# A change to a kernel

A Trainium2 kernel in raw Bass. Each change is traced through the code before it is run; then its result is given, and at the end why.

## The inputs

From the reference program:

~~~python
kernel_name = 'mk_adaln_ffn_d2_seqx_r8_7aae25'
~~~

The reference program's inputs, by name, type and shape:

~~~text
x: float32 [32, 32, 512]
condB_codebook: float32 [32]
itok_B_0_23: int32 [32]
L0_cond_weight: float32 [512, 512]
L0_cond_scale_log: float32 [512, 4, 1]
L0_cond_lora_A: float32 [64, 512]
L0_cond_lora_B: float32 [512, 64]
L0_ffn_weight_q4: int32 [8192, 16]
L0_ffn_weight_scale: float32 [8192, 1]
L0_ffn_bias: float32 [512]
L1_cond_W: float32 [512, 512]
L1_cond_b: float32 [512]
L1_cond_lora_As: float32 [32, 512, 16]
L1_cond_lora_Bs: float32 [32, 16, 512]
L1_ffn_W_gate: float16 [1792, 512]
L1_ffn_W_up: float16 [1792, 512]
L1_ffn_W_down: float16 [512, 1792]
~~~

## The kernel

This version passes the check below. Parts that the changes do not touch are left out, as marked.

~~~python
from contextlib import ExitStack
import concourse.bass as bass
from concourse import mybir
F32 = mybir.dt.float32
F32R = mybir.dt.float32r
F16 = mybir.dt.float16
BF16 = mybir.dt.bfloat16
I32 = mybir.dt.int32
ALU = mybir.AluOpType
ACT = mybir.ActivationFunctionType
AX_X = mybir.AxisListType.X
P = 128
T = 1024
D = 512
KT = D // P
NH = 2
N = T // NH
CODES = 32
CG = 4
RANK0 = 64
LORA0 = 32.0 / 64.0
GRP = 32
WARM_START = 10
R1 = 16
LORA1 = 32.0 / 16.0
SLOTS = 32
B = 32
TB = T // B
GB = P // R1
NG = B // GB
TG = GB * TB
M = 1792
MT = M // P
C_ID = 0
C_BM = C_ID + P
C_TRI = C_BM + TG
C_IOTA = C_TRI + CODES
C_N = C_IOTA + CODES
DELTA_ORDER = (0, 3, 1, 2)
FIRST = ((0, 0), (1, 0), (0, 1), (0, 3), (1, 1), (0, 2), (1, 3), (1, 2))
FIRST_OF_0 = 6
def build_program(nc, a, out):
    ctx = ExitStack()
    with ctx:
        def sb(name, shape, dt, stack=ctx):
            return stack.enter_context(nc.sbuf_tensor(name, shape, dt))
        def sem(name):
            return ctx.enter_context(nc.semaphore(name))
        con = sb("con", [P, C_N], F32)
        ones = sb("ones", [CODES, P], F32)
        codes_in = sb("codes_in", [P, CODES], F32)
        half = sb("half", [P, CODES], F32)
        code = sb("code", [P, CODES], F32)
        absc = sb("absc", [P, CODES], F32)
        peak = sb("peak", [P, 1], F32)
        rpeak = sb("rpeak", [P, 1], F32)
        step = sb("step", [P, CODES], F32)
        bound = sb("bound", [P, CODES + 1], F32)
        fresh = sb("fresh", [P, CODES], F32)
        fbound = sb("fbound", [P, CODES], F32)
        pick = sb("pick", [CODES, 3, CODES], F32)
        rank = sb("rank", [CODES, 1], F32)
        step_c = sb("step_c", [CODES, 1], F32)
        bound_c = sb("bound_c", [CODES, 1], F32)
        place = sb("place", [CODES, 2 * CODES], F32)
        jump = sb("jump", [P, 2 * CODES], F32)
        jump_hi = sb("jump_hi", [P, CODES], F32R)
        jump_lo = sb("jump_lo", [P, CODES], F32)
        njump = sb("njump", [P, 1], I32)
# ... lines 70 to 72 left out
        scale = sb("scale", [P, KT * CG], F32)
        rscale = sb("rscale", [P, KT * CG], F32)
# ... lines 75 to 87 left out
        def zone(name, size, *uses):
            got = []
            for use in uses:
                with ExitStack() as part:
                    got.append([sb(n, s, d, part) for n, s, d in use])
            sb(name, [P, size], F32)
            return got
# ... lines 95 to 103 left out
        (w0, q, w2t, dsb), (w01,), (wc_hi, wc_lo, wd_raw), (gu_w, d_w) = zone(
            "zone_l0", 4 * KT * D,
            [("w0", [P, KT, D], F32), ("q", [P, KT, D], F32), ("w2t", [P, KT, D], F32), ("dsb", [P, KT, D], F32)],
            [("w01", [P, KT, D], F32)],
            [("wc_hi", [P, KT, D], F32R), ("wc_lo", [P, KT, D], F32R), ("wd_raw", [P, MT, D], F16)],
            [("gu_w", [P, 2, 2, KT, P], F32R), ("d_w", [P, 2, D], F32R)])
        (lora_a, lora_b, idle, _, q4, s2, lev), (x_hi, x_lo), (c_hi, c_lo) = zone(
            "zone_x", 2 * KT * T,
            [("lora_a", [RANK0, D], F32), ("lora_b", [RANK0, D], F32), ("idle", [P, N], BF16),
             ("beside_x_hi", [P, KT * T - 2 * D - N // 2], F32),
             ("q4", [P, 2, D], I32), ("s2", [P, 2, D], F32), ("lev", [P, KT, D], I32)],
            [("x_hi", [P, KT, T], F32R), ("x_lo", [P, KT, T], F32R)],
            [("c_hi", [P, KT, T], F32R), ("c_lo", [P, KT, T], F32R)])
        ((w1_raw, ad_raw, bd_raw, ad_t), (x1_hi, x1_lo), (h, h_hi, h_lo, gact)) = zone(
            "zone_x1", 2 * KT * T,
            [("w1_raw", [P, KT, D], F32), ("ad_raw", [P, NG, D], F32), ("bd_raw", [P, NG, D], F32),
             ("ad_t", [P, KT, D], F32)],
            [("x1_hi", [P, KT, T], F32R), ("x1_lo", [P, KT, T], F32R)],
            [("h", [P, 2, N], F32), ("h_hi", [P, 2, N], F32R), ("h_lo", [P, 2, N], F32R),
             ("gact", [P, 2, N], F32)])
        bank = [ctx.enter_context(nc.psum_tensor(f"bank{i}", [P, N], F32)) for i in range(8)]
        acc, delta, wc = bank[0:4], bank[4:8], bank[4:8]
        codes_in_ready, con_in, slog_in, lora_in, q4_in, s2_in = (sem(n) for n in (
            "codes_in_ready", "con_in", "slog_in", "lora_in", "q4_in", "s2_in"))
# ... lines 128 to 144 left out
        def _(sp):
            sp.dma_start(codes_in[:, :], a["codebook"].to_broadcast([P, CODES])).then_inc(codes_in_ready, 16)
            sp.dma_start(lora_b[:, :], a["lora_b"]).then_inc(lora_in, 16)
            sp.dma_start(w0[:, 0, :], a["w0"][0]).then_inc(w0_in[0], 16)
            sp.dma_start(con[:, :], a["con"]).then_inc(con_in, 16)
            for t in DELTA_ORDER[1:]:
                sp.dma_start(w0[:, t, :], a["w0"][t]).then_inc(w0_in[t], 16)
            for g in range(NG):
                sp.wait_ge(ad_in[g], 16)
            sp.dma_start(q4[:, :, :], a["q4"].rearrange("(w p) n -> p w n", p=P)).then_inc(q4_in, 16)
            for w in range(2):
                src = a["s2"][w * 8:(w + 1) * 8, :].unsqueeze(1).to_broadcast([8, 16, D])
                sp.dma_start(s2[:, w, :], src).then_inc(s2_in, 16)
            for k in range(KT):
                sp.dma_start(x[:, k, :], a["x"][k * P:(k + 1) * P, :]).then_inc(x_in[k], 16)
            sp.dma_start(w1_raw[:, :, :], a["w1"].rearrange("(k p) n -> p k n", p=P)).then_inc(w1_in, 16)
            sp.dma_start(bias0[:, :], a["bias0"]).then_inc(bias_in, 16)
            sp.dma_start(bias1[:, :], a["bias1"]).then_inc(bias_in, 16)
            for g in range(NG):
                sp.wait_ge(bd_in[g], 16)
            sp.dma_start(wg_raw[:, :, :], a["wg"].rearrange("(k p) m -> p k m", p=P)).then_inc(gate_up_in, 16)
            sp.dma_start(wu_raw[:, :, :], a["wu"].rearrange("(k p) m -> p k m", p=P)).then_inc(gate_up_in, 16)
            sp.wait_ge(s["wc_done"], KT)
            sp.dma_start(wd_raw[:, :, :], a["wd"].rearrange("(t p) n -> p t n", p=P)).then_inc(down_in, 16)
            for i in range(NH * KT):
                n, m = i // KT, i % KT
                sp.wait_ge(s["out_made"], i + 1)
                sp.dma_start(out[m * P:(m + 1) * P, n * N:(n + 1) * N], x[:, m, n * N:(n + 1) * N]).then_inc(stored, 16)
            sp.wait_ge(stored, 16 * NH * KT)
        @block.gpsimd
        def _(pool):
            pool.wait_ge(slot_in, 16)
            pool.tensor_scalar(row16[:, :], slot[:, 0:NG], float(R1), 0.0, ALU.mult, ALU.add).then_inc(s["row_made"], 1)
            pool.wait_ge(s["row_made"], 1)
            pool.tensor_tensor(row[:, :], row16[:, :], slot[:, NG:NG + 1].to_broadcast([P, NG]), ALU.add
                               ).then_inc(s["row_made"], 1)
            pool.wait_ge(s["row_made"], 2)
            for g in range(NG):
                pool.indirect_dma_start(ad_raw[:, g, :], None, a["lora1_a"],
                                        bass.IndirectOffsetOnAxis(ap=row[:, g:g + 1], axis=0)).then_inc(ad_in[g], 16)
            for i, t in enumerate((3, 2)):
                pool.wait_ge(w0_in[t], 16)
                pool.wait_ge(s["dsb_made"], DELTA_ORDER.index(t) + 1)
                pool.tensor_tensor(q[:, t, :], w0[:, t, :], dsb[:, t, :], ALU.add).then_inc(s["q_sum"], 1)
                pool.wait_ge(s["q_sum"], i + 1)
                pool.wait_ge(s["rscale_made"], 1)
                q3 = q[:, t, :].rearrange("p (g n) -> p g n", g=CG)
                rs = rscale[:, t * CG:(t + 1) * CG].unsqueeze(2).to_broadcast([P, CG, P])
                pool.tensor_tensor(q3, q3, rs, ALU.mult).then_inc(s["q_made"], 1)
            pool.wait_ge(s2_in, 32)
            def w2t_low(t):
                pool.wait_ge(s["w2t_hi_made"], t)
                pool.tensor_tensor(w2t_lo[:, t - 1, :], w2t[:, t, :], w2t_hi[:, t - 1, :].bitcast(F32), ALU.subtract
                                   ).then_inc(s["w2t_lo_made"], 1)
            for t in range(KT):
                pool.wait_ge(s["levels"], t + 1)
                pool.tensor_scalar(w2t[:, t, :], lev[:, t, :], 2.0, -15.0, ALU.mult, ALU.add
                                   ).then_inc(s["levels_used"], 1)
                pool.wait_ge(s["levels_used"], t + 1)
                pool.tensor_tensor(w2t[:, t, :], w2t[:, t, :], s2[:, t // 2, :], ALU.mult).then_inc(s["w2t_made"], 1)
                if t > 1:
                    w2t_low(t - 1)
            w2t_low(KT - 1)
            for g in range(NG):
                pool.indirect_dma_start(bd_raw[:, g, :], None, a["lora1_b"],
                                        bass.IndirectOffsetOnAxis(ap=row[:, g:g + 1], axis=0)).then_inc(bd_in[g], 16)
            for k in range(KT):
                pool.wait_ge(s["w1_hi_made"], k + 1)
                pool.tensor_tensor(w1_lo[:, k, :], w1_raw[:, k, :], w1_hi[:, k, :].bitcast(F32), ALU.subtract
                                   ).then_inc(s["w1_lo_made"], 1)
            for g in range(NG):
                pool.wait_ge(s["bd_hi_made"], g + 1)
                pool.tensor_tensor(bd_lo[:, g, :], bd_raw[:, g, :], bd_hi[:, g, :].bitcast(F32), ALU.subtract
                                   ).then_inc(s["bd_lo_made"], 1)
        @block.scalar
        def _(act):
            act.dma_start(slot[:, :], a["slot"]).then_inc(slot_in, 16)
            act.dma_start(lora_a[:, :], a["lora_a"]).then_inc(lora_in, 16)
            act.dma_start(slog[:, :], a["slog"]).then_inc(slog_in, 16)
            act.wait_ge(s["ones_set"], 1)
            act.activation(spare[:, 0:1], ones[:, 0:1], ACT.Exp)
            act.wait_ge(slog_in, 16)
            act.activation(scale[:, :], slog[:, :], ACT.Exp).then_inc(s["scale_made"], 1)
            for i, t in enumerate(DELTA_ORDER):
                act.wait_ge(s["delta_made"], i + 1)
                act.activation(dsb[:, t, :], delta[t][:, :], ACT.Copy, scale=LORA0).then_inc(s["dsb_made"], 1)
            def diagonal(e, col, parity):
                if not (isinstance(e, int) and e < 2):
                    act.wait_ge(s["acc_used"], KT * (e - 1))
                for i, part in enumerate((jump, jump_lo)):
                    at = col + CODES if i == 0 else col
                    act.activation(diag[:, parity, i, :], con[:, C_ID:C_ID + P], ACT.Copy,
                                   scale=part[:, bass.ds(at, 1)]).then_inc(s["diag_made"], 1)
            act.wait_ge(con_in, 16)
            act.wait_ge(s["split_made"], 1)
            act.wait_ge(s["pairs_made"], 1)
            diagonal(0, 0, 0)
            diagonal(1, 1, 1)
            pairs = act.value_load(npairs[0:1, 0:1], min_val=1, max_val=CODES // 2 - 1)
            act.wait_ge(s["acc_used"], FIRST_OF_0)
            with act.Fori(0, pairs) as j:
                diagonal(2 * j + 2, 2 * j + 2, 0)
                diagonal(2 * j + 3, 2 * j + 3, 1)
            for k in range(KT):
                act.wait_ge(s["adt_psum"], k + 1)
                act.activation(ad_t[:, k, :], wc[k][:, :], ACT.Copy).then_inc(s["adt_made"], 1)
            def x_high(k):
                act.wait_ge(x_in[k], 16)
                act.activation(x_hi[:, k, :], x[:, k, :], ACT.Copy).then_inc(s["x_hi_made"], 1)
            act.wait_ge(s["acc_used"], KT * (2 * pairs + 2))
            for t in range(1, KT):
                act.wait_ge(s["w2t_made"], t + 1)
                act.activation(w2t_hi[:, t - 1, :], w2t[:, t, :], ACT.Copy).then_inc(s["w2t_hi_made"], 1)
                act.wait_ge(s["quant"], t + 1)
                act.activation(w01_hi[:, t - 1, :], w01[:, t, :], ACT.Copy).then_inc(s["w01_hi_made"], 1)
                act.wait_ge(s["delta_made"], KT)
                x_high(t - 1)
            x_high(KT - 1)
            for k in range(KT):
                act.wait_ge(s["wc_done"], k + 1)
                act.wait_ge(s["w01_lo_made"], KT - 1)
                act.activation(wc_hi[:, k, :], wc[k][:, :], ACT.Copy, scale=1.0 / 15.0).then_inc(s["wc_hi_made"], 1)
            act.wait_ge(w1_in, 16)
            for k in range(KT):
                act.activation(w1_hi[:, k, :], w1_raw[:, k, :], ACT.Copy).then_inc(s["w1_hi_made"], 1)
            for g in range(NG):
                act.wait_ge(bd_in[g], 16)
                act.activation(bd_hi[:, g, :], bd_raw[:, g, :], ACT.Copy).then_inc(s["bd_hi_made"], 1)
            for k in range(KT):
                act.wait_ge(s["adt_made"], k + 1)
                act.activation(ad_hi[:, k, :], ad_t[:, k, :], ACT.Copy).then_inc(s["ad_hi_made"], 1)
            act.activation(spare[:, 1:2], ones[:, 0:1], ACT.Silu)
            act.wait_ge(s["w1_lo_made"], KT)
            act.wait_ge(s["ad_lo_made"], KT)
            act.wait_ge(s["bd_lo_made"], NG)
            def x1_high(i):
                n, m = i // KT, i % KT
                act.wait_ge(s["x1_made"], i + 1)
                act.activation(x1_hi[:, m, n * N:(n + 1) * N], x[:, m, n * N:(n + 1) * N], ACT.Copy
                               ).then_inc(s["x1_hi_made"], 1)
            def low_high(n):
                act.wait_ge(s["ad_m_made"], n + 1)
                if n:
                    act.wait_ge(s["c_done"], KT)
                act.activation(ad_mhi[:, :], ad_m[:, :], ACT.Copy).then_inc(s["ad_mhi_made"], 1)
            def c_high(i):
                n, m = i // KT, i % KT
                act.wait_ge(s["c_done"], i + 1)
                act.activation(c_hi[:, m, n * N:(n + 1) * N], bank[KT * n + m][:, :], ACT.Identity,
                               bias=bias1[:, m:m + 1]).then_inc(s["c_hi_made"], 1)
# ... lines 295 to 301 left out
            act.wait_ge(gate_up_in, 32)
            def gate_weights(u, col, first=False):
                if not first:
                    act.wait_ge(s["gate_done"], u - 1)
                act.activation(gu_w[:, slot_of(u), 0, :, :], wg_raw[:, :, bass.ds(col, P)], ACT.Copy
                               ).then_inc(s["gu_w_made"], 1)
            def up_weights(u, col, first=False):
                if not first:
                    act.wait_ge(s["up_done"], u - 1)
                act.activation(gu_w[:, slot_of(u), 1, :, :], wu_raw[:, :, bass.ds(col, P)], ACT.Copy
                               ).then_inc(s["gu_w_made"], 1)
            def slot_of(u):
                return par[0]
            par = [0]
            for u in range(2):
                par[0] = u
                gate_weights(u, u * P, True)
                up_weights(u, u * P, True)
            for m in range(KT, 2 * KT):
                c_high(m)
            def hidden(u, col2, parity, more=True):
                par[0] = parity
                act.wait_ge(s["gate_done"], u + 1)
                if not (isinstance(u, int) and u < 2):
                    act.wait_ge(s["h_made"], u - 1)
                act.activation(gact[:, parity, :], bank[2 * parity][:, :], ACT.Silu).then_inc(s["gact_made"], 1)
                if more:
                    gate_weights(u + 2, col2)
                act.wait_ge(s["h_made"], u + 1)
                if not (isinstance(u, int) and u < 2):
                    act.wait_ge(s["down_done"], u - 1)
                act.activation(h_hi[:, parity, :], h[:, parity, :], ACT.Copy).then_inc(s["h_hi_made"], 1)
                if more:
                    up_weights(u + 2, col2)
            act.wait_ge(s["c_done"], 2 * KT)
            for n in range(NH):
                base = n * MT
                hidden(base, 2 * P, 0)
                hidden(base + 1, 3 * P, 1)
                with act.Fori(1, MT // 2 - 1) as i:
                    hidden(base + 2 * i, i * (2 * P) + 2 * P, 0)
                    hidden(base + 2 * i + 1, i * (2 * P) + 3 * P, 1)
                hidden(base + MT - 2, 0, 0, n == 0)
                hidden(base + MT - 1, P, 1, n == 0)
        @block.vector
        def _(dve):
            steps = [0]
            def link(ins):
                steps[0] += 1
                ins.then_inc(s["tiny"], 1)
                dve.wait_ge(s["tiny"], steps[0])
            dve.memset(idle[:, :], 0.0).then_inc(s["idle_set"], 1)
            dve.memset(ones[:, :], 1.0).then_inc(s["ones_set"], 1)
            dve.memset(bound[:, 0:1], -2.0)
            dve.memset(bound[:, CODES:CODES + 1], 2.0)
            dve.memset(step[:, CODES - 1:CODES], 0.0)
            link(dve.memset(fresh[:, CODES - 1:CODES], 0.0))
            dve.wait_ge(codes_in_ready, 16)
            link(dve.scalar_tensor_tensor(out=absc[:, :], in0=codes_in[:, :], scalar=-1.0, in1=codes_in[:, :],
                                          op0=ALU.mult, op1=ALU.max))
            link(dve.tensor_reduce(peak[:, :], absc[:, :], AX_X, ALU.max))
            link(dve.tensor_scalar(peak[:, :], peak[:, :], 1e-8, None, ALU.max))
            link(dve.reciprocal(rpeak[:, :], peak[:, :]))
            dve.tensor_scalar(code[:, :], codes_in[:, :], rpeak[:, 0:1], None, ALU.mult)
            link(dve.tensor_scalar(half[:, :], codes_in[:, :], rpeak[:, 0:1], 0.5, ALU.mult, ALU.mult))
            dve.tensor_tensor(step[:, 0:CODES - 1], code[:, 1:CODES], code[:, 0:CODES - 1], ALU.subtract)
            link(dve.tensor_tensor(bound[:, 1:CODES], half[:, 0:CODES - 1], half[:, 1:CODES], ALU.add))
            d = CODES // 4
            while d:
                mid = bound[:, d:CODES:2 * d]
                link(dve.tensor_tensor(mid, mid, bound[:, 0:CODES - d:2 * d], ALU.max))
                link(dve.tensor_tensor(mid, mid, bound[:, 2 * d:CODES + 1:2 * d], ALU.min))
                d //= 2
            link(dve.tensor_tensor(fresh[:, 0:CODES - 1], bound[:, 1:CODES], bound[:, 0:CODES - 1], ALU.is_gt))
            link(dve.tensor_reduce(peak[:, :], fresh[:, :], AX_X, ALU.add))
            dve.tensor_scalar(njump[:, :], peak[:, :], -1.0, 2.0, ALU.add, ALU.max)
            link(dve.tensor_tensor(fbound[:, :], bound[:, 1:CODES + 1], fresh[:, :], ALU.mult))
            dve.wait_ge(con_in, 16)
            for i, (col, src, mask) in enumerate(((rank, fresh, C_TRI), (step_c, step, C_ID), (bound_c, fbound, C_ID))):
                ins = dve.scalar_tensor_tensor(out=pick[:, i, :], in0=src[0:CODES, :], scalar=1.0,
                                               in1=con[0:CODES, mask:mask + CODES], op0=ALU.mult, op1=ALU.mult,
                                               accum_out=col[:, :])
            link(ins)
            iota = con[0:CODES, C_IOTA:C_IOTA + CODES]
            dve.tensor_scalar(place[:, 0:CODES], iota, rank[:, 0:1], bound_c[:, 0:1], ALU.is_equal, ALU.mult)
            dve.tensor_scalar(place[:, CODES:2 * CODES], iota, rank[:, 0:1], step_c[:, 0:1], ALU.is_equal,
                              ALU.mult).then_inc(s["place_made"], 1)
            dve.tensor_scalar(npairs[:, :], njump[:, :], 1, None, ALU.logical_shift_right).then_inc(s["pairs_made"], 1)
            dve.wait_ge(s["scale_made"], 1)
            dve.reciprocal(rscale[:, :], scale[:, :]).then_inc(s["rscale_made"], 1)
            def add_lora(t):
                dve.wait_ge(w0_in[t], 16)
                dve.wait_ge(s["dsb_made"], DELTA_ORDER.index(t) + 1)
                return dve.tensor_tensor(q[:, t, :], w0[:, t, :], dsb[:, t, :], ALU.add)
            def by_scale(t):
                rs = rscale[:, t * CG:(t + 1) * CG].unsqueeze(2).to_broadcast([P, CG, P])
                q3 = q[:, t, :].rearrange("p (g n) -> p g n", g=CG)
                return dve.tensor_tensor(q3, q3, rs, ALU.mult)
            link(add_lora(0))
            dve.wait_ge(s["jump_made"], 1)
            dve.tensor_copy(jump[:, :], bank[3][:, 0:2 * CODES]).then_inc(s["jump_read"], 1)
            dve.wait_ge(s["jump_read"], 1)
            dve.tensor_copy(jump_hi[:, :], jump[:, CODES:2 * CODES])
            dve.wait_ge(s["rscale_made"], 1)
            link(by_scale(0))
            dve.tensor_tensor(jump_lo[:, :], jump[:, CODES:2 * CODES], jump_hi[:, :].bitcast(F32), ALU.subtract
                              ).then_inc(s["split_made"], 1)
            for e, t in FIRST:
                if (e, t) == (0, 1):
                    link(add_lora(1))
                    link(by_scale(1))
                elif e == 0 and t > 1:
                    dve.wait_ge(s["q_made"], 4 - t)
                dve.tensor_scalar(above[:, e, t, :], q[:, t, :], jump[:, e:e + 1], None, ALU.is_gt
                                  ).then_inc(s["above_first"], 1)
            def compare(e, col, parity):
                dve.wait_ge(s["acc_used"], KT * (e - 1))
                for half_ in range(2):
                    two = slice(2 * half_, 2 * half_ + 2)
                    dve.tensor_scalar(above[:, parity, two, :], q[:, two, :], jump[:, bass.ds(col, 1)], None,
                                      ALU.is_gt).then_inc(s["above_made"], 1)
            def level(t):
                w, high = t // 2, t % 2
                if high:
                    dve.tensor_scalar(lev[:, t, :], q4[:, w, :], 4, 15, ALU.logical_shift_right,
                                      ALU.bitwise_and).then_inc(s["levels"], 1)
                else:
                    dve.tensor_scalar(lev[:, t, :], q4[:, w, :], 15, None, ALU.bitwise_and
                                      ).then_inc(s["levels"], 1)
            pairs = dve.value_load(npairs[0:1, 0:1], min_val=1, max_val=CODES // 2 - 1)
            dve.wait_ge(q4_in, 16)
            level(0)
            level(1)
            dve.wait_ge(s["acc_used"], FIRST_OF_0)
            with dve.Fori(0, pairs) as j:
                compare(2 * j + 2, 2 * j + 2, 0)
                compare(2 * j + 3, 2 * j + 3, 1)
            level(2)
            level(3)
            def w01_low(t):
                dve.wait_ge(s["w01_hi_made"], t)
                dve.tensor_tensor(w01_lo[:, t - 1, :], w01[:, t, :], w01_hi[:, t - 1, :].bitcast(F32), ALU.subtract
                                  ).then_inc(s["w01_lo_made"], 1)
            def weight(t, groups):
                dve.wait_ge(s["acc_used"], KT * (2 * pairs + 1) + t + 1)
                n = groups.stop - groups.start
                at = slice(groups.start * P, groups.stop * P)
                sc = scale[:, t * CG + groups.start:t * CG + groups.stop].unsqueeze(2).to_broadcast([P, n, P])
                link(dve.scalar_tensor_tensor(out=w01[:, t, at].rearrange("p (g n) -> p g n", g=n),
                                              in0=acc[t][:, at].rearrange("p (g n) -> p g n", g=n),
                                              scalar=code[:, 0:1], in1=sc, op0=ALU.add, op1=ALU.mult))
                return dve.tensor_tensor(w01[:, t, at], w01[:, t, at], dsb[:, t, at], ALU.add)
            weight(0, slice(0, CG // 2)).then_inc(s["quant_first"], 1)
            weight(0, slice(CG // 2, CG)).then_inc(s["quant"], 1)
            for t in range(1, KT):
                weight(t, slice(0, CG)).then_inc(s["quant"], 1)
                w01_low(t)
            def x_low(k):
                dve.wait_ge(s["x_hi_made"], k + 1)
                dve.tensor_tensor(x_lo[:, k, :], x[:, k, :], x_hi[:, k, :].bitcast(F32), ALU.subtract
                                  ).then_inc(s["x_lo_made"], 1)
# ... lines 463 to 478 left out
            def x1_sum(i):
                n, m = i // KT, i % KT
                at = x[:, m, n * N:(n + 1) * N]
                dve.wait_ge(s["x1_done"], i + 1)
                dve.scalar_tensor_tensor(out=at, in0=bank[KT * n + m][:, :], scalar=bias0[:, m:m + 1], in1=at,
                                         op0=ALU.add, op1=ALU.add).then_inc(s["x1_made"], 1)
            def x1_low(i):
                n, m = i // KT, i % KT
                dve.wait_ge(s["x1_hi_made"], i + 1)
                dve.tensor_tensor(x1_lo[:, m, n * N:(n + 1) * N], x[:, m, n * N:(n + 1) * N],
                                  x1_hi[:, m, n * N:(n + 1) * N].bitcast(F32), ALU.subtract).then_inc(s["x1_lo_made"], 1)
            def low_mask(n):
                dve.wait_ge(s["low_done"], n + 1)
                if n:
                    dve.wait_ge(s["ad_mlo_made"], 1)
                mask = con[:, C_BM:C_BM + TG].unsqueeze(1).to_broadcast([P, 2, TG])
                dve.tensor_tensor(ad_m[:, :].rearrange("p (g t) -> p g t", g=2),
                                  bank[KT * n + 3][:, :].rearrange("p (g t) -> p g t", g=2), mask, ALU.mult
                                  ).then_inc(s["ad_m_made"], 1)
                dve.wait_ge(s["ad_mhi_made"], n + 1)
                dve.tensor_tensor(ad_mlo[:, :], ad_m[:, :], ad_mhi[:, :].bitcast(F32), ALU.subtract
                                  ).then_inc(s["ad_mlo_made"], 1)
            def c_low(i):
                n, m = i // KT, i % KT
                dve.wait_ge(s["c_hi_made"], i + 1)
                dve.scalar_tensor_tensor(out=c_lo[:, m, n * N:(n + 1) * N], in0=bank[KT * n + m][:, :],
                                         scalar=bias1[:, m:m + 1], in1=c_hi[:, m, n * N:(n + 1) * N].bitcast(F32),
                                         op0=ALU.add, op1=ALU.subtract).then_inc(s["c_lo_made"], 1)
            dve.wait_ge(bias_in, 32)
            for n in range(NH):
# ... lines 509 to 516 left out
            low_mask(1)
            def down_weights(u, parity, t):
                if not (isinstance(u, int) and u < 2):
                    dve.wait_ge(s["down_done"], u - 1)
                dve.tensor_copy(d_w[:, parity, :].unsqueeze(1), wd_raw[:, bass.ds(t, 1), :]).then_inc(s["d_w_made"], 1)
            for m in range(KT, 2 * KT):
                c_low(m)
            dve.wait_ge(down_in, 16)
            dve.wait_ge(s["c_done"], 2 * KT)
            def hidden(u, t, parity):
                dve.wait_ge(s["gact_made"], u + 1)
                dve.wait_ge(s["up_done"], u + 1)
                if not (isinstance(u, int) and u < 2):
                    dve.wait_ge(s["h_lo_made"], u - 1)
                dve.tensor_tensor(h[:, parity, :], gact[:, parity, :], bank[2 * parity + 1][:, :], ALU.mult
                                  ).then_inc(s["h_made"], 1)
                down_weights(u, parity, t)
                dve.wait_ge(s["h_hi_made"], u + 1)
                dve.tensor_tensor(h_lo[:, parity, :], h[:, parity, :], h_hi[:, parity, :].bitcast(F32), ALU.subtract
                                  ).then_inc(s["h_lo_made"], 1)
            def out_sum(n):
                for m in range(KT):
                    at = x[:, m, n * N:(n + 1) * N]
                    if m < KT - 1:
                        dve.wait_ge(s["sum_done"], (KT - 1) * n + m + 1)
                    else:
                        dve.wait_ge(s["down_done"], (n + 1) * MT)
                    dve.tensor_tensor(at, bank[KT + m][:, :], at, ALU.add).then_inc(s["out_made"], 1)
            for n in range(NH):
                base = n * MT
                hidden(base, 0, 0)
                if n:
                    out_sum(n - 1)
                hidden(base + 1, 1, 1)
                with dve.Fori(1, MT // 2) as i:
                    hidden(base + 2 * i, 2 * i, 0)
                    hidden(base + 2 * i + 1, 2 * i + 1, 1)
            out_sum(NH - 1)
        @block.tensor
        def _(pe):
            def keep_warm(count):
                for _ in range(count):
                    pe.matmul(bank[0][:, :], idle[:, 0:P], idle[:, :], start=True, stop=True)
            pe.wait_ge(s["idle_set"], 1)
            keep_warm(WARM_START)
            pe.wait_ge(lora_in, 32)
            for t in DELTA_ORDER:
                if t == DELTA_ORDER[2]:
                    pe.wait_ge(s["ones_set"], 1)
                    pe.wait_ge(s["place_made"], 1)
                    pe.matmul(bank[3][:, 0:2 * CODES], ones[:, :], place[:, :], start=True, stop=True
                              ).then_inc(s["jump_made"], 1)
                pe.matmul(delta[t][:, :], lora_b[:, t * P:(t + 1) * P], lora_a[:, :], start=True, stop=True
                          ).then_inc(s["delta_made"], 1)
            def turn(g, k):
                return pe.transpose(wc[k][:, g * P:(g + 1) * P], ad_raw[:, g, k * P:(k + 1) * P],
                                    con[:, C_ID:C_ID + P])
            def add_jump(e, parity):
                pe.wait_ge(s["diag_made"], 2 * e + 2)
                for t in range(KT):
                    if t % 2 == 0:
                        pe.wait_ge(s["above_made"], 2 * e - 3 + t // 2)
                    for part in range(2):
                        mm = pe.matmul(acc[t][:, :], diag[:, parity, part, :], above[:, parity, t, :],
                                       start=False, stop=False, skip_group_check=True)
                    mm.then_inc(s["acc_used"], 1)
            pe.wait_ge(s["jump_read"], 1)
            for i, (e, t) in enumerate(FIRST):
                if i == 2:
                    pe.wait_ge(con_in, 16)
                    pe.wait_ge(s["dsb_made"], KT)
                    for g in range(NG - 1):
                        pe.wait_ge(ad_in[g], 16)
                        for k in range(KT):
                            turn(g, k)
                pe.wait_ge(s["diag_made"], 2 * e + 2)
                pe.wait_ge(s["above_first"], i + 1)
                for part in range(2):
                    mm = pe.matmul(acc[t][:, :], diag[:, e, part, :], above[:, e, t, :],
                                   start=(e == 0 and part == 0), stop=False, skip_group_check=True)
                mm.then_inc(s["acc_used"], 1)
            pe.wait_ge(ad_in[NG - 1], 16)
            for k in range(KT):
                turn(NG - 1, k).then_inc(s["adt_psum"], 1)
            pe.wait_ge(s["pairs_made"], 1)
            pairs = pe.value_load(npairs[0:1, 0:1], min_val=1, max_val=CODES // 2 - 1)
            with pe.Fori(0, pairs) as j:
                add_jump(2 * j + 2, 0)
                add_jump(2 * j + 3, 1)
            def three(dst, w_hi, w_lo, v_hi, v_lo, start, stop):
                pe.matmul(dst, w_hi, v_hi, start=start, stop=False)
                pe.matmul(dst, w_hi, v_lo, start=False, stop=False)
                return pe.matmul(dst, w_lo, v_hi, start=False, stop=stop)
            for t in range(KT):
                if t == 0:
# ... lines 612 to 616 left out
                for k in range(KT):
# ... lines 618 to 626 left out
                    if t == KT - 1:
                        mm.then_inc(s["wc_done"], 1)
            for k in range(KT):
                pe.wait_ge(s["wc_hi_made"], k + 1)
                pe.wait_ge(s["wc_lo_made"], k + 1)
                pe.wait_ge(s["x_lo_made"], k + 1)
                for m in range(KT):
                    mm = three(bank[m][:, :], wc_hi[:, k, m * P:(m + 1) * P], wc_lo[:, k, m * P:(m + 1) * P],
                               x_hi[:, k, 0:N], x_lo[:, k, 0:N], k == 0, k == KT - 1)
                    if k == KT - 1:
                        mm.then_inc(s["x1_done"], 1)
            for m in range(KT):
                for k in range(KT):
                    mm = three(bank[KT + m][:, :], wc_hi[:, k, m * P:(m + 1) * P], wc_lo[:, k, m * P:(m + 1) * P],
                               x_hi[:, k, N:T], x_lo[:, k, N:T], k == 0, k == KT - 1)
                mm.then_inc(s["x1_done"], 1)
            for n in range(NH):
                pe.wait_ge(s["x1_lo_made"], (n + 1) * KT)
                for gg in range(2):
                    g = 2 * n + gg
                    for k in range(KT):
                        mm = three(bank[KT * n + 3][:, gg * TG:(gg + 1) * TG], ad_hi[:, k, g * P:(g + 1) * P],
                                   ad_lo[:, k, g * P:(g + 1) * P], x1_hi[:, k, g * TG:(g + 1) * TG],
                                   x1_lo[:, k, g * TG:(g + 1) * TG], k == 0, k == KT - 1)
                mm.then_inc(s["low_done"], 1)
                for m in range(KT):
                    if m == KT - 1:
# ... lines 654 to 658 left out
                    for gg in range(2):
                        g = 2 * n + gg
                        mm = three(bank[KT * n + m][:, gg * TG:(gg + 1) * TG], bd_hi[:, g, m * P:(m + 1) * P],
                                   bd_lo[:, g, m * P:(m + 1) * P], ad_mhi[:, gg * TG:(gg + 1) * TG],
                                   ad_mlo[:, gg * TG:(gg + 1) * TG], False, gg == 1)
                    mm.then_inc(s["c_done"], 1)
            def gate_up(u, parity, n):
                tok = slice(n * N, (n + 1) * N)
                for part in range(2):
                    pe.wait_ge(s["gu_w_made"], 2 * u + part + 1)
                    if not (isinstance(u, int) and u < 2):
                        if part == 0:
                            pe.wait_ge(s["h_made"], u - 1)
                    for k in range(KT):
                        w = gu_w[:, parity, part, k, :]
                        pe.matmul(bank[2 * parity + part][:, :], w, c_hi[:, k, tok], start=(k == 0), stop=False)
                        mm = pe.matmul(bank[2 * parity + part][:, :], w, c_lo[:, k, tok], start=False,
                                       stop=(k == KT - 1))
                    mm.then_inc(s["up_done" if part else "gate_done"], 1)
            def down(u, parity, first=False, last=False):
                pe.wait_ge(s["d_w_made"], u + 1)
                pe.wait_ge(s["h_hi_made"], u + 1)
                pe.wait_ge(s["h_lo_made"], u + 1)
                for m in range(KT):
                    w = d_w[:, parity, m * P:(m + 1) * P]
                    pe.matmul(bank[KT + m][:, :], w, h_hi[:, parity, :], start=first, stop=False,
                              skip_group_check=True)
                    mm = pe.matmul(bank[KT + m][:, :], w, h_lo[:, parity, :], start=False, stop=last,
                                   skip_group_check=True)
                    if last and m < KT - 1:
                        mm.then_inc(s["sum_done"], 1)
                mm.then_inc(s["down_done"], 1)
            for n in range(NH):
                base = n * MT
                if n == 0:
                    pe.wait_ge(s["c_lo_made"], KT)
                    gate_up(0, 0, 0)
                gate_up(base + 1, 1, n)
                if n:
                    pe.wait_ge(s["out_made"], KT)
                else:
                    pe.wait_ge(s["c_lo_made"], 2 * KT)
                down(base, 0, first=True)
                with pe.Fori(1, MT // 2) as i:
                    gate_up(base + 2 * i, 0, n)
                    down(base + 2 * i - 1, 1)
                    gate_up(base + 2 * i + 1, 1, n)
                    down(base + 2 * i, 0)
                if n + 1 < NH:
                    gate_up(base + MT, 0, n + 1)
                down(base + MT - 1, 1, last=True)
def host_constants(np):
    con = np.zeros((P, C_N), np.float32)
    con[:, C_ID:C_ID + P] = np.eye(P)
    rows, toks = np.arange(P)[:, None], np.arange(TG)[None, :]
    con[:, C_BM:C_BM + TG] = np.where(rows // R1 == toks // TB, LORA1, 0.0)
    con[:CODES, C_TRI:C_TRI + CODES] = np.tril(np.ones((CODES, CODES)))
    con[:, C_IOTA:C_IOTA + CODES] = np.arange(1, CODES + 1)
    return con
def kernel(**inputs):
    import numpy as np
    import concourse.bacc as bacc
    from concourse import mybir as mb
    from concourse.bass_utils import run_bass_kernel_spmd as run
# ... lines 723 to 746 left out
    aps = {k: nc.dram_tensor("in_" + k, x.shape, mb.dt.from_np(x.dtype), kind="ExternalInput").ap()
           for k, x in arrays.items()}
    out = nc.dram_tensor("out_t", (D, T), mb.dt.float32, kind="ExternalOutput").ap()
# ... lines 750 to 753 left out
~~~

## The check

Each version is built for the chip and then run in the instruction-level simulator with its race detector on. The run must end, and the outputs must be finite and agree with the reference within bounds. A version can fail by a data race, a semaphore race, a deadlock, NaN or inf, wrong values, a read of memory that it has not written, or a refusal by the build. The simulator fills memory that was never written with NaN and refuses most reads of bytes that still belong to an earlier tile. The race detector takes semaphore waits and drains, with what follows from them, as order. Queue order serves between TensorE's matmuls and transposes, except in the row-tile case below; on another engine it does not order a compute instruction's write after an earlier compute instruction's read, whatever the distance. It also counts as data races, when nothing orders them, two engines on one PSUM bank and 32-partition quadrant, reads included; two matmuls from different row tiles of one tiling mode into one bank and quadrant; and two Pool instructions in which different Q7 cores both read or both write the same 16 partitions, the cores being counted from each operand's start partition. A wait on an engine's compute instruction covers its earlier compute instructions. Most reads of SBUF or PSUM bytes last written under another tensor's name are refused, padding included.

## Change 1, to the kernel above

~~~diff
--- before.py
+++ after.py
@@ -20,7 +20,7 @@
 RANK0 = 64
 LORA0 = 32.0 / 64.0
 GRP = 32
-WARM_START = 10
+WARM_START = 9
 R1 = 16
 LORA1 = 32.0 / 16.0
 SLOTS = 32
@@ -31,6 +31,7 @@
 TG = GB * TB
 M = 1792
 MT = M // P
+HALVES = (slice(0, N // 2), slice(N // 2, N))
 C_ID = 0
 C_BM = C_ID + P
 C_TRI = C_BM + TG
@@ -218,16 +219,13 @@
                                    ).then_inc(s["bd_lo_made"], 1)
         @block.scalar
         def _(act):
+            act.dma_start(lora_a[:, :], a["lora_a"]).then_inc(lora_in, 16)
             act.dma_start(slot[:, :], a["slot"]).then_inc(slot_in, 16)
-            act.dma_start(lora_a[:, :], a["lora_a"]).then_inc(lora_in, 16)
             act.dma_start(slog[:, :], a["slog"]).then_inc(slog_in, 16)
             act.wait_ge(s["ones_set"], 1)
             act.activation(spare[:, 0:1], ones[:, 0:1], ACT.Exp)
             act.wait_ge(slog_in, 16)
             act.activation(scale[:, :], slog[:, :], ACT.Exp).then_inc(s["scale_made"], 1)
-            for i, t in enumerate(DELTA_ORDER):
-                act.wait_ge(s["delta_made"], i + 1)
-                act.activation(dsb[:, t, :], delta[t][:, :], ACT.Copy, scale=LORA0).then_inc(s["dsb_made"], 1)
             def diagonal(e, col, parity):
                 if not (isinstance(e, int) and e < 2):
                     act.wait_ge(s["acc_used"], KT * (e - 1))
@@ -235,11 +233,15 @@
                     at = col + CODES if i == 0 else col
                     act.activation(diag[:, parity, i, :], con[:, C_ID:C_ID + P], ACT.Copy,
                                    scale=part[:, bass.ds(at, 1)]).then_inc(s["diag_made"], 1)
-            act.wait_ge(con_in, 16)
-            act.wait_ge(s["split_made"], 1)
-            act.wait_ge(s["pairs_made"], 1)
-            diagonal(0, 0, 0)
+            for i, t in enumerate(DELTA_ORDER):
+                if i == KT - 1:
+                    act.wait_ge(con_in, 16)
+                    act.wait_ge(s["split_made"], 1)
+                    diagonal(0, 0, 0)
+                act.wait_ge(s["delta_made"], i + 1)
+                act.activation(dsb[:, t, :], delta[t][:, :], ACT.Copy, scale=LORA0).then_inc(s["dsb_made"], 1)
             diagonal(1, 1, 1)
+            act.wait_ge(s["pairs_made"], 2)
             pairs = act.value_load(npairs[0:1, 0:1], min_val=1, max_val=CODES // 2 - 1)
             act.wait_ge(s["acc_used"], FIRST_OF_0)
             with act.Fori(0, pairs) as j:
@@ -319,6 +321,16 @@
                 up_weights(u, u * P, True)
             for m in range(KT, 2 * KT):
                 c_high(m)
+            def hidden_last(u, parity):
+                act.wait_ge(s["h_made"], u - 1)
+                act.wait_ge(s["down_done"], u - 1)
+                for i, tok in enumerate(HALVES):
+                    act.wait_ge(s["gate_done"], u + 1 + i)
+                    act.activation(gact[:, parity, tok], bank[2 * parity][:, tok], ACT.Silu
+                                   ).then_inc(s["gact_made"], 1)
+                for i, tok in enumerate(HALVES):
+                    act.wait_ge(s["h_made"], u + 1 + i)
+                    act.activation(h_hi[:, parity, tok], h[:, parity, tok], ACT.Copy).then_inc(s["h_hi_made"], 1)
             def hidden(u, col2, parity, more=True):
                 par[0] = parity
                 act.wait_ge(s["gate_done"], u + 1)
@@ -342,14 +354,21 @@
                     hidden(base + 2 * i, i * (2 * P) + 2 * P, 0)
                     hidden(base + 2 * i + 1, i * (2 * P) + 3 * P, 1)
                 hidden(base + MT - 2, 0, 0, n == 0)
-                hidden(base + MT - 1, P, 1, n == 0)
+                if n == 0:
+                    hidden(base + MT - 1, P, 1)
+                else:
+                    hidden_last(base + MT - 1, 1)
         @block.vector
         def _(dve):
             steps = [0]
-            def link(ins):
+            def mark(ins):
                 steps[0] += 1
                 ins.then_inc(s["tiny"], 1)
-                dve.wait_ge(s["tiny"], steps[0])
+                return steps[0]
+            def after(number):
+                dve.wait_ge(s["tiny"], number)
+            def link(ins):
+                after(mark(ins))
             dve.memset(idle[:, :], 0.0).then_inc(s["idle_set"], 1)
             dve.memset(ones[:, :], 1.0).then_inc(s["ones_set"], 1)
             dve.memset(bound[:, 0:1], -2.0)
@@ -362,33 +381,50 @@
             link(dve.tensor_reduce(peak[:, :], absc[:, :], AX_X, ALU.max))
             link(dve.tensor_scalar(peak[:, :], peak[:, :], 1e-8, None, ALU.max))
             link(dve.reciprocal(rpeak[:, :], peak[:, :]))
-            dve.tensor_scalar(code[:, :], codes_in[:, :], rpeak[:, 0:1], None, ALU.mult)
-            link(dve.tensor_scalar(half[:, :], codes_in[:, :], rpeak[:, 0:1], 0.5, ALU.mult, ALU.mult))
-            dve.tensor_tensor(step[:, 0:CODES - 1], code[:, 1:CODES], code[:, 0:CODES - 1], ALU.subtract)
-            link(dve.tensor_tensor(bound[:, 1:CODES], half[:, 0:CODES - 1], half[:, 1:CODES], ALU.add))
-            d = CODES // 4
+            half_made = mark(dve.tensor_scalar(half[:, :], codes_in[:, :], rpeak[:, 0:1], 0.5, ALU.mult, ALU.mult))
+            code_made = mark(dve.tensor_scalar(code[:, :], codes_in[:, :], rpeak[:, 0:1], None, ALU.mult))
+            after(half_made)
+            bound_made = mark(dve.tensor_tensor(bound[:, 1:CODES], half[:, 0:CODES - 1], half[:, 1:CODES], ALU.add))
+            after(code_made)
+            step_made = mark(dve.tensor_tensor(step[:, 0:CODES - 1], code[:, 1:CODES], code[:, 0:CODES - 1],
+                                               ALU.subtract))
+            after(bound_made)
+            root = bound[:, CODES // 2:CODES // 2 + 1]
+            left, right = (bound[:, i:i + 1] for i in (CODES // 4, 3 * CODES // 4))
+            dve.tensor_tensor(left, left, root, ALU.min)
+            link(dve.tensor_tensor(right, right, root, ALU.max))
+            d = CODES // 8
             while d:
                 mid = bound[:, d:CODES:2 * d]
                 link(dve.tensor_tensor(mid, mid, bound[:, 0:CODES - d:2 * d], ALU.max))
                 link(dve.tensor_tensor(mid, mid, bound[:, 2 * d:CODES + 1:2 * d], ALU.min))
                 d //= 2
-            link(dve.tensor_tensor(fresh[:, 0:CODES - 1], bound[:, 1:CODES], bound[:, 0:CODES - 1], ALU.is_gt))
-            link(dve.tensor_reduce(peak[:, :], fresh[:, :], AX_X, ALU.add))
-            dve.tensor_scalar(njump[:, :], peak[:, :], -1.0, 2.0, ALU.add, ALU.max)
-            link(dve.tensor_tensor(fbound[:, :], bound[:, 1:CODES + 1], fresh[:, :], ALU.mult))
+            fresh_made = mark(dve.tensor_tensor(fresh[:, 0:CODES - 1], bound[:, 1:CODES], bound[:, 0:CODES - 1],
+                                                ALU.is_gt))
+            dve.wait_ge(s["scale_made"], 1)
+            dve.reciprocal(rscale[:, :], scale[:, :]).then_inc(s["rscale_made"], 1)
+            after(fresh_made)
+            fbound_made = mark(dve.tensor_tensor(fbound[:, :], bound[:, 1:CODES + 1], fresh[:, :], ALU.mult))
+            count_made = mark(dve.tensor_reduce(peak[:, :], fresh[:, :], AX_X, ALU.add))
             dve.wait_ge(con_in, 16)
-            for i, (col, src, mask) in enumerate(((rank, fresh, C_TRI), (step_c, step, C_ID), (bound_c, fbound, C_ID))):
-                ins = dve.scalar_tensor_tensor(out=pick[:, i, :], in0=src[0:CODES, :], scalar=1.0,
-                                               in1=con[0:CODES, mask:mask + CODES], op0=ALU.mult, op1=ALU.mult,
-                                               accum_out=col[:, :])
-            link(ins)
+            def diagonal_sum(col, i, src, mask):
+                return dve.scalar_tensor_tensor(out=pick[:, i, :], in0=src[0:CODES, :], scalar=1.0,
+                                                in1=con[0:CODES, mask:mask + CODES], op0=ALU.mult, op1=ALU.mult,
+                                                accum_out=col[:, :])
+            diagonal_sum(rank, 0, fresh, C_TRI)
+            after(step_made)
+            diagonal_sum(step_c, 1, step, C_ID)
+            after(fbound_made)
+            picked = mark(diagonal_sum(bound_c, 2, fbound, C_ID))
+            after(count_made)
+            dve.tensor_scalar(njump[:, :], peak[:, :], -1.0, 2.0, ALU.add, ALU.max).then_inc(s["pairs_made"], 1)
+            after(picked)
             iota = con[0:CODES, C_IOTA:C_IOTA + CODES]
             dve.tensor_scalar(place[:, 0:CODES], iota, rank[:, 0:1], bound_c[:, 0:1], ALU.is_equal, ALU.mult)
             dve.tensor_scalar(place[:, CODES:2 * CODES], iota, rank[:, 0:1], step_c[:, 0:1], ALU.is_equal,
                               ALU.mult).then_inc(s["place_made"], 1)
+            dve.wait_ge(s["pairs_made"], 1)
             dve.tensor_scalar(npairs[:, :], njump[:, :], 1, None, ALU.logical_shift_right).then_inc(s["pairs_made"], 1)
-            dve.wait_ge(s["scale_made"], 1)
-            dve.reciprocal(rscale[:, :], scale[:, :]).then_inc(s["rscale_made"], 1)
             def add_lora(t):
                 dve.wait_ge(w0_in[t], 16)
                 dve.wait_ge(s["dsb_made"], DELTA_ORDER.index(t) + 1)
@@ -401,11 +437,11 @@
             dve.wait_ge(s["jump_made"], 1)
             dve.tensor_copy(jump[:, :], bank[3][:, 0:2 * CODES]).then_inc(s["jump_read"], 1)
             dve.wait_ge(s["jump_read"], 1)
-            dve.tensor_copy(jump_hi[:, :], jump[:, CODES:2 * CODES])
+            link(dve.tensor_copy(jump_hi[:, :], jump[:, CODES:2 * CODES]))
+            dve.tensor_tensor(jump_lo[:, :], jump[:, CODES:2 * CODES], jump_hi[:, :].bitcast(F32), ALU.subtract
+                              ).then_inc(s["split_made"], 1)
             dve.wait_ge(s["rscale_made"], 1)
             link(by_scale(0))
-            dve.tensor_tensor(jump_lo[:, :], jump[:, CODES:2 * CODES], jump_hi[:, :].bitcast(F32), ALU.subtract
-                              ).then_inc(s["split_made"], 1)
             for e, t in FIRST:
                 if (e, t) == (0, 1):
                     link(add_lora(1))
@@ -428,6 +464,7 @@
                 else:
                     dve.tensor_scalar(lev[:, t, :], q4[:, w, :], 15, None, ALU.bitwise_and
                                       ).then_inc(s["levels"], 1)
+            dve.wait_ge(s["pairs_made"], 2)
             pairs = dve.value_load(npairs[0:1, 0:1], min_val=1, max_val=CODES // 2 - 1)
             dve.wait_ge(q4_in, 16)
             level(0)
@@ -534,6 +571,18 @@
                 dve.wait_ge(s["h_hi_made"], u + 1)
                 dve.tensor_tensor(h_lo[:, parity, :], h[:, parity, :], h_hi[:, parity, :].bitcast(F32), ALU.subtract
                                   ).then_inc(s["h_lo_made"], 1)
+            def hidden_last(u, t, parity):
+                dve.wait_ge(s["h_lo_made"], u - 1)
+                down_weights(u, parity, t)
+                for i, tok in enumerate(HALVES):
+                    dve.wait_ge(s["gact_made"], u + 1 + i)
+                    dve.wait_ge(s["up_done"], u + 1 + i)
+                    dve.tensor_tensor(h[:, parity, tok], gact[:, parity, tok], bank[2 * parity + 1][:, tok], ALU.mult
+                                      ).then_inc(s["h_made"], 1)
+                for i, tok in enumerate(HALVES):
+                    dve.wait_ge(s["h_hi_made"], u + 1 + i)
+                    dve.tensor_tensor(h_lo[:, parity, tok], h[:, parity, tok], h_hi[:, parity, tok].bitcast(F32),
+                                      ALU.subtract).then_inc(s["h_lo_made"], 1)
             def out_sum(n):
                 for m in range(KT):
                     at = x[:, m, n * N:(n + 1) * N]
@@ -548,9 +597,12 @@
                 if n:
                     out_sum(n - 1)
                 hidden(base + 1, 1, 1)
-                with dve.Fori(1, MT // 2) as i:
+                with dve.Fori(1, MT // 2 - n) as i:
                     hidden(base + 2 * i, 2 * i, 0)
                     hidden(base + 2 * i + 1, 2 * i + 1, 1)
+                if n:
+                    hidden(base + MT - 2, MT - 2, 0)
+                    hidden_last(base + MT - 1, MT - 1, 1)
             out_sum(NH - 1)
         @block.tensor
         def _(pe):
@@ -598,7 +650,7 @@
             pe.wait_ge(ad_in[NG - 1], 16)
             for k in range(KT):
                 turn(NG - 1, k).then_inc(s["adt_psum"], 1)
-            pe.wait_ge(s["pairs_made"], 1)
+            pe.wait_ge(s["pairs_made"], 2)
             pairs = pe.value_load(npairs[0:1, 0:1], min_val=1, max_val=CODES // 2 - 1)
             with pe.Fori(0, pairs) as j:
                 add_jump(2 * j + 2, 0)
@@ -675,10 +727,22 @@
                         mm = pe.matmul(bank[2 * parity + part][:, :], w, c_lo[:, k, tok], start=False,
                                        stop=(k == KT - 1))
                     mm.then_inc(s["up_done" if part else "gate_done"], 1)
-            def down(u, parity, first=False, last=False):
+            def gate_up_last(u, parity, n):
+                for i, tok in enumerate(HALVES):
+                    at = slice(n * N + tok.start, n * N + tok.stop)
+                    for part in range(2):
+                        pe.wait_ge(s["gu_w_made"], 2 * u + part + 1)
+                        pe.wait_ge(s["h_made"], u - 1)
+                        for k in range(KT):
+                            w = gu_w[:, parity, part, k, :]
+                            pe.matmul(bank[2 * parity + part][:, tok], w, c_hi[:, k, at], start=(k == 0), stop=False)
+                            mm = pe.matmul(bank[2 * parity + part][:, tok], w, c_lo[:, k, at], start=False,
+                                           stop=(k == KT - 1))
+                        mm.then_inc(s["up_done" if part else "gate_done"], 1)
+            def down(u, parity, first=False, last=False, halves=1):
                 pe.wait_ge(s["d_w_made"], u + 1)
-                pe.wait_ge(s["h_hi_made"], u + 1)
-                pe.wait_ge(s["h_lo_made"], u + 1)
+                pe.wait_ge(s["h_hi_made"], u + halves)
+                pe.wait_ge(s["h_lo_made"], u + halves)
                 for m in range(KT):
                     w = d_w[:, parity, m * P:(m + 1) * P]
                     pe.matmul(bank[KT + m][:, :], w, h_hi[:, parity, :], start=first, stop=False,
@@ -699,14 +763,20 @@
                 else:
                     pe.wait_ge(s["c_lo_made"], 2 * KT)
                 down(base, 0, first=True)
-                with pe.Fori(1, MT // 2) as i:
+                with pe.Fori(1, MT // 2 - n) as i:
                     gate_up(base + 2 * i, 0, n)
                     down(base + 2 * i - 1, 1)
                     gate_up(base + 2 * i + 1, 1, n)
                     down(base + 2 * i, 0)
-                if n + 1 < NH:
+                if n == 0:
                     gate_up(base + MT, 0, n + 1)
-                down(base + MT - 1, 1, last=True)
+                    down(base + MT - 1, 1, last=True)
+                else:
+                    gate_up(base + MT - 2, 0, n)
+                    down(base + MT - 3, 1)
+                    gate_up_last(base + MT - 1, 1, n)
+                    down(base + MT - 2, 0)
+                    down(base + MT - 1, 1, last=True, halves=2)
 def host_constants(np):
     con = np.zeros((P, C_N), np.float32)
     con[:, C_ID:C_ID + P] = np.eye(P)
~~~

### Trace

1. Hunks in diff order.
- `WARM_START` 10 to 9: warm matmuls into bank 0. New `HALVES` = columns 0:256 and 256:512.
- ACT queue start: `lora_a` load now precedes `slot`.
- ACT: the `dsb` copies move after `diagonal`'s definition; `diagonal(0, 0, 0)` sits before the fourth copy; the `pairs_made` wait becomes 2.
- ACT: new `hidden_last` on `gact`, `h_hi`, bank 2, with `gate_done`, `gact_made`, `h_made`, `h_hi_made`, `down_done`.
- DVE: `link` is split into `mark`/`after`; the codebook chain is reordered; the first level of the clamp tree is replaced; `pairs_made` is incremented twice; `jump_lo` is made earlier.
- DVE: new `hidden_last` on `h`, `h_lo`, `d_w`, bank 3; the loop is one trip shorter for n=1.
- PE: `pairs_made` wait 2, new `gate_up_last` on banks 2 and 3, `down` takes `halves`, and the n=1 tail is unrolled.

2. Start of the queues. `slot_in` and `lora_in` keep their counts of 16 and 32. One warm matmul fewer touches only bank 0, which is overwritten later with `start=True`. Nothing depends on the order of these loads.

3. Can ACT now deadlock before its fourth `dsb` copy? It waits `split_made` 1. DVE reaches that after `link(add_lora(0))`, which needs `dsb_made` 1 and `w0_in[0]`, and after `jump_made` 1. PE issues the jump matmul at `DELTA_ORDER[2]`, needing `ones_set` and `place_made`. DVE's path to `place_made` needs `codes_in_ready`, `scale_made` and `con_in`. ACT increments `scale_made` before any `dsb` copy. There is no cycle. Pool's q for tile 3 needs `dsb_made` 2 and for tile 2 needs 4; neither gates the split.

4. PE over FIRST. i=0 needs `diag_made` 2, from `diagonal(0)`. i=1 is (1,0) and needs 4, which `diagonal(1)` gives after all the copies. i=2 waits `dsb_made` 4 before writing transposes over the delta banks, so those reads are finished. `diagonal` reads `jump` and `jump_lo`; `split_made` follows both writes, and `con_in` is awaited.

5. DVE chain. `half` and `code` are read after `half_made` and `code_made`. Tree: root is bound 16, left is 8, right is 24. Formerly 8 became min(max(b8,-2),b16) and 24 became min(max(b24,b16),2). Interior bounds are sums of two halves of values normalised to at most 1 in magnitude, so the -2 and 2 clamps did nothing. The results match. Left has no mark, but the link on right covers earlier DVE instructions. The next level has d=4, mid 4,12,20,28 against 0,8,16,24 and 8,16,24,32, then d=2 and d=1.

6. Remaining chain. `fresh` is awaited before `fbound`, the count and the rank pick; `step_made`, `fbound_made` and `count_made` are each awaited before use. `peak` is rewritten only after `reciprocal` was linked. `picked` covers all three `accum_out` columns. `place` reads them afterwards. `njump` gives `pairs_made` 1, awaited; `npairs` gives 2, and ACT, PE and DVE all wait 2 before `value_load`. Both increments come from one engine in order.

7. `jump_hi` is linked before `jump_lo` reads it; `by_scale(0)` follows `link(add_lora(0))` and the `rscale_made` wait. The chain holds.

8. Unit counts with MT=14, n=1, base=14. The PE loop now runs i=1..5: gate_up 16, down 15, gate_up 17, down 16, up to gate_up 24, down 23, gate_up 25, down 24. The tail is gate_up 26, down 25, gate_up_last 27, down 26, down 27. DVE runs hidden 16..25, then 26 and `hidden_last(27)`. ACT's loop also covers 16..25, then 26 and 27. Each unit appears once per engine.

9. Tail semaphores, u=27. ACT waits `h_made` 26 and `down_done` 26 (downs 0..25, issued before gate_up_last): reachable. `gu_w_made` needs 55 and 56; 28 units give 56. Half increments give `gate_done` 28 and 29, `up_done` 28 and 29, `gact_made` 28 and 29, `h_made` 28 and 29, `h_hi_made` and `h_lo_made` 28 and 29. `down(..., halves=2)` waits 29 on both. `out_sum(1)` waits `sum_done` 4..6 and `down_done` 28. No hang.

10. Buffer reuse in the tail. `gact[1]` was last read by h of unit 25, covered by `h_made` 26. `h_hi[1]` and `h_lo[1]` were last read by down 25, covered by `down_done` 26 on ACT and, through `down_weights`, on DVE. `h[1]` was read by ACT's h_hi 25, which DVE awaited in hidden(25). SBUF is in order.

11. PSUM in the tail. Parity 1 gives gate bank 2 and up bank 3. PE order: gate half 0 into bank 2 columns 0:256 (`gate_done` 28), up half 0 into bank 3 columns 0:256 (`up_done` 28), gate half 1 into bank 2 columns 256:512, up half 1 into bank 3 columns 256:512. ACT reads `bank[2 * parity][:, tok]` for half 0 after `gate_done` 28. Is that read ordered before PE's second gate group? PE's waits before that group are `gu_w_made` 55 and `h_made` 26, both met earlier. It never waits on `gact_made` 28. So ACT's read of bank 2, all four quadrants, and PE's write into bank 2 are unordered.

12. Do disjoint columns save it? The Trainium skill's PSUM page says a collision goes by bank and 32-partition quadrant whatever the columns, and that guarding must be by bank. The check counts the same. The same pattern holds on bank 3: DVE reads `bank[2 * parity + 1][:, tok]` half 0 after `up_done` 28, while PE's up half 1 waits only `h_made` 26, not 28.

13. Values in the halves: `start=True` on half 1 clears the bank's bits, but half 0's group is complete, so no sum is lost. In the old full-width form each bank had only one group before its reader, so no such overlap existed.

14. Left-out lines (semaphore list, `wc` section) contain nothing that could add a wait inside `gate_up_last`, which is printed whole.

15. Ranking: no deadlock or missing data was found earlier. The unordered pair in bank 2, ACT's Silu of half 0 against PE's gate matmuls of half 1, exists on every schedule; bank 3 repeats it with DVE. The forecast is a data race reported by the detector in the last hidden unit.

Verdict before the run: it fails with a data race (chance of passing: 4 in 100).

### Result

The version failed with a data race.

~~~text
PsumBankConflict: PSUM bank conflict (core 0): Activation READ(bank2) and the earlier PE WRITE(bank2) both use PSUM bank 2, partitions 0-31, and nothing orders them: the earlier instruction is PE instruction #1070 and engine Activation is only synchronized with PE instructions through #1054.
Prior Instruction I-1814 :  PE Matmult out=[dt.float32@bank2_set+256:[[512, 128], [1, 256]]] in=[dt.float32r@c_lo_set+3840:[[4096, 128], [1, 256]], dt.float32r@gu_w_set+1408:[[2048, 128], [1, 128]]] start_tensor_calc=False stop_tensor_calc=True tile_size=(128, 128) tile_position=(0, 0)  update:S[gate_done]++1
Current Instruction I-549 : ACT Activation wait:S[gate_done]>=28 out=[dt.float32@gact_set+512:[[1024, 128], [1, 256]]] in=[dt.float32@bank2_set:[[512, 128], [1, 256]], 0, 1, 0] func=ActivationFunctionType.Silu  update:S[gact_made]++1
~~~

## Trying a fix

Steps 11 and 12 found it. PE #1070 is the closing `c_lo` matmul of gate half 1, at `bank2_set+256`; I-549 is the half-0 Silu, released by `gate_done` 28. Bank 3 repeats it. Half 1 needs banks 0 and 1, free at `h_made` 27.

~~~diff
--- before.py
+++ after.py
@@ -327,5 +327,5 @@
                 for i, tok in enumerate(HALVES):
                     act.wait_ge(s["gate_done"], u + 1 + i)
-                    act.activation(gact[:, parity, tok], bank[2 * parity][:, tok], ACT.Silu
+                    act.activation(gact[:, parity, tok], bank[2 * (parity - i)][:, tok], ACT.Silu
                                    ).then_inc(s["gact_made"], 1)
                 for i, tok in enumerate(HALVES):
@@ -578,5 +578,5 @@
                     dve.wait_ge(s["gact_made"], u + 1 + i)
                     dve.wait_ge(s["up_done"], u + 1 + i)
-                    dve.tensor_tensor(h[:, parity, tok], gact[:, parity, tok], bank[2 * parity + 1][:, tok], ALU.mult
+                    dve.tensor_tensor(h[:, parity, tok], gact[:, parity, tok], bank[2 * (parity - i) + 1][:, tok], ALU.mult
                                       ).then_inc(s["h_made"], 1)
                 for i, tok in enumerate(HALVES):
@@ -733,9 +733,9 @@
                     for part in range(2):
                         pe.wait_ge(s["gu_w_made"], 2 * u + part + 1)
-                        pe.wait_ge(s["h_made"], u - 1)
+                        pe.wait_ge(s["h_made"], u - 1 + i)
                         for k in range(KT):
                             w = gu_w[:, parity, part, k, :]
-                            pe.matmul(bank[2 * parity + part][:, tok], w, c_hi[:, k, at], start=(k == 0), stop=False)
-                            mm = pe.matmul(bank[2 * parity + part][:, tok], w, c_lo[:, k, at], start=False,
+                            pe.matmul(bank[2 * (parity - i) + part][:, tok], w, c_hi[:, k, at], start=(k == 0), stop=False)
+                            mm = pe.matmul(bank[2 * (parity - i) + part][:, tok], w, c_lo[:, k, at], start=False,
                                            stop=(k == KT - 1))
                         mm.then_inc(s["up_done" if part else "gate_done"], 1)
~~~

Half 0 keeps banks 2 and 3, while half 1 takes banks 0 and 1. `h_made` 27 follows DVE's bank 1 read and, through `gact_made` 27, ACT's bank 0 read of unit 26. That count needs no later PE work, so no cycle arises, and no semaphore gains an increment. Later matmuls use only banks 4 to 7. The remaining risk is a second fault hidden behind the stopped run, which is small since nearly everything earlier had executed. Chance of passing: 91 in 100.

The patched version passed the check.

The pass confirms the bank choice with `h_made` 27; the patched version was not run on a chip. The patch cures the fault and keeps the halves. It gives up the freedom of half 1's matmuls, gate and up alike, to start before unit 26's product. "Half 1 needs banks 0 and 1" is too strong: banks 2 and 3 would serve if gate half 1 waited for `gact_made` 28 and up half 1 for `h_made` 28.

## Why change 1 failed

PSUM access by two engines must be ordered by bank and 32-partition quadrant, whatever the columns; the check and the Trainium skill's PSUM page both say so. Unchanged `gate_up` is protected because it has one group per bank, and the bank's next use waits `h_made` `u - 1`, after its readers.

A run on a chip could go wrong: the skill page reports error 1004 and wrong reads when the accesses overlap. Whether they would overlap in time was not tried on a chip.

The trace in hindsight. The forecast was right. Step 11 decided it, and step 12 closed the disjoint-column escape by the bank and quadrant rule. The message confirms the pair of step 11. The bank 3 pair of step 12 was not reported; the patched version lacks it, since half 1 of the up product now goes to bank 1. The pass also supports steps 3, 6 and 9 in the simulator, as the reordered start and the 28 and 29 counts stay unchanged there.

To carry over. When a PSUM result is split into column halves so that a reader can start early, check that the next half's matmuls go to another bank or wait for that reader. Then check that the other bank's previous readers are waited for too.
